# A change to a kernel

A Trainium2 kernel in raw Bass. Each change is traced through the code before it is run; then its result is given, and at the end why.

## The inputs

From the reference program:

~~~python
kernel_name = 'mk_recurrent_d2_jaxref_r8_4ec2f4'
~~~

The reference program's inputs, by name, type and shape:

~~~text
L0_attn_x: float32 [16, 512, 128]
L0_attn_w_att_val: float32 [16, 8, 8]
L0_attn_wv_w: float32 [128, 128]
L0_attn_wv_b: float32 [128]
L0_attn_out_w: float32 [128, 128]
L0_attn_out_b: float32 [128]
L0_ffn_W1: float32 [8, 128, 512]
L0_ffn_W2: float32 [8, 512, 128]
L0_ffn_Wg: float32 [128, 8]
L0_ffn_bg: float32 [8]
L1_attn_wq: float32 [128, 128]
L1_attn_wk: float32 [128, 128]
L1_attn_wv: float32 [128, 128]
L1_attn_wgq: float32 [128, 64]
L1_attn_wgk: float32 [128, 64]
L1_attn_wgv: float32 [128, 64]
L1_attn_r_out_w: float32 [64, 128]
L1_attn_gate_local_w: float32 [16, 8]
L1_attn_gate_remote_w: float32 [16, 8]
L1_attn_w_out: float32 [128, 128]
L1_ffn_wqkv: float32 [2, 128, 1536]
L1_ffn_q_scale: float32 [2, 64]
L1_ffn_k_scale: float32 [2, 64]
L1_ffn_wo: float32 [2, 512, 128]
L1_ffn_ln_g: float32 [2, 128]
L1_ffn_ln_b: float32 [2, 128]
L1_ffn_w1: float32 [2, 128, 682]
L1_ffn_b1: float32 [2, 682]
L1_ffn_w2: float32 [2, 341, 128]
L1_ffn_b2: float32 [2, 128]
~~~

## The kernel

This version passes the check below. Parts that the changes do not touch are left out, as marked.

~~~python
import collections
from contextlib import ExitStack
import numpy as np
import concourse.bass as bass
from concourse import mybir
ALU = mybir.AluOpType
ACT = mybir.ActivationFunctionType
AX = mybir.AxisListType
F32 = mybir.dt.float32
BF16 = mybir.dt.bfloat16
I32 = mybir.dt.int32
P = 128
B, T, E = 16, 512, 128
NT = T // P
H0, D0 = 16, 8
# ... lines 16 to 22 left out
WIN = 32
LH, NL = 8, 64
POOL = T // NL
FH, FD, FW = 8, 64, 64
INNER = FH * FD
HID = int(E * 4 * 2 / 3)
HC = [(c, min(P, HID - c)) for c in range(0, HID, P)]
DEPTH = 2
PAIRS = FH // 2
NW = T // FW
SPLIT = 3
STACK = SPLIT * SPLIT * D0
ROWS = STACK + 2
G = H0 // 4
KEYS = 2 * WIN
WBLOCKS = T // WIN
UNITS = 12
EPS = 1e-5
# ... lines 41 to 49 stand in the diff
LAYER = 89
LAYER_AT = 1
FEED_AT = ((67, 1), (5.8, 0.25))
UNIT = 4.4
FINISH = 11.2
QKV = 8
HEAD_SCALE = float(D0) ** -0.5
QK_SCALE = 8.0
def shape_constants():
# ... lines 59 to 67 left out
    q, k = np.arange(P)[:, None] % FW, np.arange(2 * FW)[None, :]
    band = (k >= q) & (k <= q + FW)
    c["band_q"] = np.where(np.concatenate([band & ((np.arange(P)[:, None] >= FW) | (k >= FW)), band], axis=1), 0.0, MASKED)
    q = np.arange(T)[None, :]
    odd, k = np.arange(P)[:, None] // FW, np.arange(P)[:, None] % FW
    own = q // FW % 2 == odd
    c["band_k"] = np.where(np.where(own, k <= q % FW, (k >= q % FW) & (q >= FW)), 0.0, MASKED)
# ... lines 75 to 79 left out
    head = np.arange(P) // D0
    c["picks"] = np.stack([head % 2 == 0, head % 2 == 1, head % 4 < 2, head % 4 >= 2], axis=1).astype(np.float32)
    c["blocks"] = np.kron(np.eye(H0), np.ones((D0, 1))).astype(np.float32)
# ... lines 83 to 86 left out
    half = np.arange(0, FD, 2, dtype=np.float32)
    freq = np.arange(T, dtype=np.float32)[:, None] * (1.0 / 10000.0 ** (half / FD)).astype(np.float32)
    freq = np.concatenate([freq, freq], axis=1)
    base = (half + 0.4 * FD) / (1.4 * FD)
    scale = base[None, :] ** ((np.arange(T) - T // 2) / float(FW // 2))[:, None]
    scale = np.concatenate([scale, scale], axis=1)
    sign = np.where(np.arange(FD) < FD // 2, -1.0, 1.0)
    rot = np.stack([np.cos(freq) * scale, np.sin(freq) * scale * sign,
                    np.cos(freq) / scale, np.sin(freq) / scale * sign])
    c["rotary"] = rot.reshape(4, NT, P, FD).transpose(2, 0, 1, 3).reshape(P, 4 * T // P * FD).astype(np.float32)
# ... lines 97 to 100 left out
class Banks:
# ... lines 102 to 115 left out
    def brought(self, product, engine):
        return self.outs[product][engine]
# ... lines 118 to 121 left out
        for semaphore, value in self.outs[self.plan[n]].values() if n >= 0 else ():
# ... lines 123 to 130 left out
def in_order(*plans):
    at = [(float(np.interp(slot, *times)), i, n, (product, engines, emptied))
          for i, (times, plan, emptied) in enumerate(plans) for n, (slot, product, engines) in enumerate(plan)]
    return [entry for _, _, _, entry in sorted(at, key=lambda a: a[:3])]
# ... lines 135 to 139 left out
def mixer_kernel(nc, x_in, att_w, wv0T, wv0_b, wo0T, wo0_b, W12, Wg, bg, wq, wk, wv, wgq, wgk, wgv,
# ... lines 141 to 143 left out
    with ctx:
# ... lines 145 to 147 left out
        def sem(name):
            sems.append(ctx.enter_context(nc.semaphore(name)))
            return sems[-1]
# ... lines 151 to 155 left out
        blocks, pick = sb("blocks", [P, H0]), sb("pick", [P, FH, P], BF16)
        att_c, attW = sb("att_c", [P, D0]), sb("attW", [P, E])
# ... lines 158 to 163 left out
        gcol, gateW = sb("gcol", [P, 2]), sb("gateW", [P, 2, H0])
        wqkv_s, wo_s = sb("wqkv_s", [P, DEPTH, 3 * INNER]), sb("wo_s", [P, DEPTH, INNER // P, E])
        w1_s, w2_s = sb("w1_s", [P, DEPTH, 2 * HID]), sb("w2_s", [P, DEPTH, len(HC), E])
        b1_s, b2_s = sb("b1_s", [P, DEPTH, 2, len(HC)]), sb("b2_s", [P, DEPTH, E])
        lng_s, lnb_s = sb("lng_s", [P, DEPTH]), sb("lnb_s", [P, DEPTH])
        qks = sb("qks", [P, DEPTH, 2, FD])
        rotf = sb("rotf", [P, DEPTH, 4, NT, FD])
# ... lines 171 to 175 left out
        V_a = sb("V_a", [P, NT, H0, D0 + 1])
# ... lines 177 to 190 left out
        V_b, V_l = sb("V_b", [P, WBLOCKS, H0 // 2, 2 * (D0 + 1)]), sb("V_l", [P, LH // 2, 2 * (D0 + 1)])
# ... lines 192 to 196 left out
        rem_b, gate_b = sb("rem_b", [P, NT, NL]), sb("gate_b", [P, NT, 2, H0])
# ... lines 198 to 204 left out
        kT = sb("kT", [P, PAIRS, FW + T])
        V_f, V_s = sb("V_f", [P, NT, FH, FD + 1]), sb("V_s", [P, NT, FH, FD + 1])
# ... lines 207 to 219 left out
        used[0] = 0
        oT_f = take_area(INNER // P * T).rearrange("p (c t) -> p c t", t=T)
        gelu_f, u_f = take_area(T), take_area(len(HC) * T).rearrange("p (c t) -> p c t", t=T)
        otok_f = sb("otok_f", [P, 2, NT, P])
        gelu_l, u_l = (gelu_f, prob_b[2]), (tuple(u_f[:, c, :] for c in range(len(HC))), (kq_a[:, 0, :], kq_a[:, 1, :], s_a[:]))
        def scratch(name, shape):
# ... lines 226 to 232 stand in the diff
                last = nc.tensor.transpose(dst[0:n, t * P:(t + 1) * P], src[:, t, :], ident[:])
            last.then_inc(inc, 1)
        def chain(eng, s):
            count = [0]
            def link(ins):
                count[0] += 1
# ... lines 239 to 241 left out
        s_weights, s_setup, s_zeroed = sem("weights"), sem("setup"), sem("zeroed")
        m_early, m_filled, m_x = sem("m_early"), sem("m_filled"), [sem(f"m_x{c}") for c in range(4)]
        m_var, m_rstd, m_xn, m_dve = sem("m_var"), sem("m_rstd"), sem("m_xn"), sem("m_dve")
        m_tposed, m_tout, m_logits = sem("m_tposed"), sem("m_tout"), sem("m_logits")
        m_hot, m_ranks, m_pos, m_sorted = sem("m_hot"), sem("m_ranks"), sem("m_pos"), sem("m_sorted")
        m_w, m_xs, m_ys = ([sem(f"{n}{i}") for i in range(k)] for n, k in (("m_w", 3), ("m_xs", 4), ("m_ys", 2)))
        m_slotT, m_slotT_out, m_hid, m_gelu, m_y, m_y_out = (
            sem(n) for n in ("m_slotT", "m_slotT_out", "m_hid", "m_gelu", "m_y", "m_y_out"))
        rotary = kq_a[:].rearrange("p a t -> p (a t)").rearrange("p (a t d) -> p a t d", a=4, d=FD)
# ... lines 251 to 264 left out
        w_spare = V_f[:].rearrange("p t h c -> p (t h c)")
# ... lines 266 to 283 left out
        with nc.Block() as block:
            @block.sync
            def _(sp):
# ... lines 287 to 294 left out
                zeros, rows = prob_f[:].rearrange("p r t -> p (r t)"), xs_d.rearrange("(p r) f -> p (r f)", p=P)
                fills = range(0, SLOTS * E // P, PR_F * T)
                for at in fills:
                    n = min(PR_F * T, SLOTS * E // P - at)
                    sp.dma_start(rows[:, at:at + n], zeros[:, 0:n]).then_inc(m_filled, 16)
                loads = [(ident_bf[:], consts["ident_bf"]),
# ... lines 301 to 313 left out
                         (Kst_a[STACK:ROWS, :, :, :].rearrange("p r h t -> p (r h t)"), consts["ones_bf"])]
                for l in range(DEPTH):
# ... lines 316 to 327 left out
                sp.dma_start(rotary, consts["rotary"].rearrange("p (a t d) -> p a t d", a=4, d=FD)).then_inc(s_weights, 16)
# ... lines 329 to 428 left out
            def _(act):
                for r in range(B):
# ... lines 431 to 433 left out
                    nc.scalar.activation(kq_a[:, r % 2, :], banks[r % 2][:], ACT.Copy).then_inc(m_tout, 1)
# ... lines 435 to 442 left out
            def _(dve):
# ... lines 444 to 446 left out
                nc.vector.memset(kT[:, :, 0:FW], 0.0)
                nc.vector.memset(V_s[FW:P, 0], 0.0)
# ... lines 449 to 452 left out
                last = nc.vector.memset(V_a[:, :, :, D0:D0 + 1], 1.0)
# ... lines 454 to 456 left out
                for a in range(2):
                    half, one = slice(64 * a, 64 * a + 64), slice((D0 + 1) * a + D0, (D0 + 1) * (a + 1))
# ... lines 459 to 533 left out
                def rotary_tables(l, a):
                    s = qks[:, l, a, :].unsqueeze(1)
                    nc.vector.tensor_tensor(rotf[:, l, 2 * a], rotary[:, 2 * a], s.to_broadcast([P, NT, FD]), ALU.mult)
                    for lo in (0, FD // 2):
                        hi = FD // 2 - lo
# ... lines 539 to 541 left out
                for j in range(NBLK + 2):
                    if j < NBLK:
                        slots_out(j)
                    if j == 8:
                        dve.wait_ge(s_setup, 1)
                        blk = blocks[:].unsqueeze(2).to_broadcast([P, H0, D0])
                        nc.vector.tensor_tensor(attW[:].rearrange("p (h e) -> p h e", e=D0), blk,
                                                att_c[:].unsqueeze(1).to_broadcast([P, H0, D0]), ALU.mult)
                        for g in range(2):
                            nc.vector.tensor_scalar(gateW[:, g, :], blocks[:], gcol[:, g:g + 1], None, ALU.mult)
                    if j in range(10, 10 + 2 * DEPTH):
                        rotary_tables((j - 10) // 2, j % 2)
                    if j >= 2:
                        outputs_out(j - 2)
                nc.vector.memset(V_f[:, :, :, FD:FD + 1], 1.0)
        def engine_sems(p):
            return {e: sem(f"{p}_emptied_by_{e}") for e in ("act", "dve")}
        a_x_in, a_xn, a_split, a_spill = (sem(n) for n in ("a_x_in", "a_xn", "a_split", "a_spill"))
        a_stack = [sem(f"a_stack{g}") for g in range(G)]
        a_mparts, a_mrow = sem("a_mparts"), [sem(f"a_mrow{g}") for g in range(G)]
        a_av, a_og, a_tanh, a_x1 = (sem(n) for n in ("a_av", "a_og", "a_tanh", "a_x1"))
        a_pos, a_y = sem("a_pos"), sem("a_y")
        a_filled, a_emptied = sem("a_filled"), engine_sems("a")
        h_emptied, h_mparts = engine_sems("h"), sem("h_mparts")
        a_dve_step = sem("a_dve_step")
        b_xn, b_pool, b_turned, b_prob, b_av, b_out, b_gate, b_mix = (
            sem(n) for n in ("b_xn", "b_pool", "b_turned", "b_prob", "b_av", "b_out", "b_gate", "b_mix"))
        f_xn_kept, f_x_kept, f_s_kept = sem("f_xn_kept"), sem("f_x_kept"), sem("f_s_kept")
        b_emptied = engine_sems("b")
        f_filled, f_emptied, y_emptied = sem("f_filled"), engine_sems("f"), engine_sems("y")
        f_dve_step = sem("f_dve_step")
        f_var, f_rstd = ([sem(f"{n}{l}") for l in range(DEPTH)] for n in ("f_var", "f_rstd"))
        a_var, a_rstd, b_var, b_rstd = sem("a_var"), sem("a_rstd"), sem("b_var"), sem("b_rstd")
        f_moved, f_sq, f_root, f_rot, f_mparts = (sem(n) for n in ("f_moved", "f_sq", "f_root", "f_rot", "f_mparts"))
        f_wo, f_mid = sem("f_wo"), sem("f_mid")
        f_x, f_w2 = ([sem(f"{n}{l}") for l in range(DEPTH)] for n in ("f_x", "f_w2"))
        f_tanh, f_out, f_stored = sem("f_tanh"), sem("f_out"), sem("f_stored")
        first = [[("first", g, j, t) for j in range(4) for t in range(NT)] for g in range(G)]
        second = [[("second", g, k, j) for k in range(NT) for j in range(4)] for g in range(G)]
        plan_head = [(4.5, "xnT", ["act"]), (6, "xw", ["act"]), (6, "v", ["dve"])]
        plan_head += [(16 + 0.7 * n, f, ["dve"]) for n, f in enumerate(first[0])] + [(29, ("mT", 0), ["act"])]
        plan_a = []
        for g in range(G):
            for n in range(16):
# ... lines 586 to 599 left out
        for l in range(DEPTH):
            s0, half = LAYER_AT + LAYER * l, (plan_x, plan_y)[l]
            for t in range(NT + 2):
                if t >= 2:
                    plan_x += [(s0 + QKV * (t - 2) + 10 + 0.2 * a, ("qkT", l, t - 2, a), ["act"]) for a in range(2)]
                if t < NT:
                    at = s0 + (3 * t if t < 2 else QKV * (t - 2) + 10.5)
                    plan_x += [(at + 0.3 * n, (product, l, t), ["act"]) for n, product in enumerate(("fq", "fk", "fv"))]
                if t >= 2:
                    plan_x += [(s0 + QKV * (t - 2) + 12, ("ffirst", l, t - 2, a), ["dve"]) for a in range(2)]
            plan_x += [(s0 + 39, ("fmT", l), ["act"])]
            for n in range(PAIRS + 2):
                at = s0 + 41 + UNIT * n
                if n < PAIRS:
                    plan_x += [(at, ("fsecond", l, n, a), ["act"]) for a in range(2)]
                if n >= 2:
                    plan_x += [(at + 1.2, ("foT", l, n - 2), ["act"])]
                if 0 < n <= PAIRS:
                    plan_x += [(at + 2 + 0.3 * h, ("fav", l, n - 1, h), ["dve"]) for h in range(2)]
# ... lines 619 to 621 left out
            if l + 1 < DEPTH:
                half += [(feed_slot(l, 21), ("fnext", l), ["act"])]
        def layernorm(at, link, src, dst, stats, mv, rs, inc, var, rstd, count):
# ... lines 625 to 627 left out
            yield at
# ... lines 629 to 632 left out
            yield at + 0.3
# ... lines 634 to 638 left out
        def split(at, link, src, res, parts, inc):
            link(nc.vector.tensor_copy(parts[0], src))
            yield at + 0.1
            link(nc.vector.tensor_tensor(res, src, parts[0], ALU.subtract))
            yield at + 0.2
            link(nc.vector.tensor_copy(parts[1], res))
            yield at + 0.3
            link(nc.vector.tensor_tensor(res, res, parts[1], ALU.subtract))
            yield at + 0.4
            nc.vector.tensor_copy(parts[2], res).then_inc(inc, 1)
        def split_max(link, nmax, mhi, parts, inc):
            link(nc.vector.tensor_copy(mhi, nmax))
# ... lines 651 to 665 stand in the diff
            load_stack(sp, dq_a, dk_a, 4 * g, 4, Qst_a[:, g % RING], Kst_a[:, g % RING], a_stack[g])
        def head_sync(sp, bk, b, after_body):
            yield 0
            if after_body:
                sp.wait_ge(a_x1, 1)
            sp.dma_start(x_a[:], x_in[b, :, :].rearrange("o (n p) f -> p (o n) f", p=P)).then_inc(a_x_in, 16)
            yield 9.5
            sp.wait_ge(a_split, 1)
            spill(sp, parts_a[:, 1], parts_a[:, 0], dq_a, dk_a, a_spill)
            yield 12
            sp.wait_ge(a_spill, SPILLED)
# ... lines 677 to 683 left out
            sp.wait_ge(*bk.brought(("mT", 0), "act"))
            max_to_stack(sp, mT_a[:, 0, :], Qst_a[:, 0], a_mrow[0])
            for landed, count in ((a_stack[0], STACKED), (a_stack[1], STACKED), (a_mrow[0], 16)):
                sp.wait_ge(landed, count)
        def a_sync(sp, bk):
            for g in range(G):
                yield A_GROUP[g] - 1
                if g:
                    sp.wait_ge(*bk.brought(("mT", g), "act"))
# ... lines 693 to 697 left out
        def head_tensor(pe, bk):
# ... lines 699 to 702 left out
            pe.wait_ge(*bk.brought("xnT", "act"))
# ... lines 704 to 708 left out
            for n, f in enumerate(first[0]):
                _, _, j, t = f
                yield 16 + 0.7 * n
                if n == 0:
                    pe.wait_ge(a_stack[0], STACKED)
                nc.tensor.matmul(bk.take(pe, f)[:], Qst_a[0:STACK, 0, j, t * P:(t + 1) * P],
                                 Kst_a[0:STACK, 0, j, :], start=True, stop=True).then_inc(a_filled, 1)
# ... lines 716 to 718 left out
        def a_tensor(pe, bk):
            def first_pass(g, n):
                _, _, j, t = f = first[g][n]
                if n == 0 and g >= RING:
                    pe.wait_ge(a_stack[g], STACKED)
                nc.tensor.matmul(bk.take(pe, f)[:], Qst_a[0:STACK, g % RING, j, t * P:(t + 1) * P],
                                 Kst_a[0:STACK, g % RING, j, :], start=True, stop=True).then_inc(a_filled, 1)
# ... lines 726 to 728 left out
            def values(g, k):
                pe.wait_ge(*bk.brought(("second", g, k, 3), "act"))
# ... lines 731 to 733 left out
                for j in range(4):
                    last = nc.tensor.matmul(acc_a[32 * j:32 * j + D0 + 1, :], V_a[:, k, 4 * g + j, :],
# ... lines 736 to 760 left out
            pe.wait_ge(*bk.brought(("oT", G - 1), "dve"))
            transposes(bk.take(pe, "otokT"), otok_a, inc=a_filled)
            yield A_PROJ + 2
            pe.wait_ge(*bk.brought("otokT", "act"))
# ... lines 765 to 779 left out
        def head_gpsimd(pool):
            yield 1
            pool.wait_ge(a_var, 1)
            nc.gpsimd.tensor_tensor(rs_a[:, 1, :], rs_a[:, 0, :], minus_half[:, 0:NT], ALU.pow).then_inc(a_rstd, 1)
        def head_scalar(act, bk, after_body):
            yield 4.6
            for n, product in enumerate(("xnT", "xw")):
                nc.scalar.activation(kq_a[:, n, :], bk.full(act, product)[:], ACT.Copy).then_inc(h_emptied["act"], 1)
# ... lines 788 to 792 left out
            nc.scalar.activation(mT_a[:, 0, :], bk.full(act, ("mT", 0))[0:8, :], ACT.Copy).then_inc(h_emptied["act"], 1)
        def a_scalar(act, bk):
            def bring(product, dst, func=ACT.Copy, rows=P, **kw):
                nc.scalar.activation(dst, bk.full(act, product)[0:rows, :], func, **kw).then_inc(a_emptied["act"], 1)
            for g in range(G):
# ... lines 798 to 802 left out
                if g + 1 < G:
# ... lines 804 to 806 left out
                    bring(("mT", g + 1), mT_a[:, (g + 1) % 2, :], rows=8)
# ... lines 808 to 811 left out
                nc.scalar.activation(og_a[:], acc_a[:], ACT.Copy).then_inc(a_og, 1)
# ... lines 813 to 818 left out
        def head_vector(dve, bk, link, after_body):
# ... lines 820 to 825 left out
            nc.vector.tensor_tensor(V_a[:, :, :, 0:D0], ps[:].rearrange("p (t h d) -> p t h d", t=NT, d=D0),
                                    bv0[:].rearrange("p (h d) -> p h d", d=D0).unsqueeze(1)
                                    .to_broadcast([P, NT, H0, D0]), ALU.add).then_inc(emptied, 1)
            yield 6.5
            dve.wait_ge(*bk.brought("xw", "act"))
            yield from split(6.5, link, kq_a[:], kq_a[:], [parts_a[:, :, c, :] for c in range(SPLIT)], a_split)
# ... lines 832 to 837 left out
            dve.wait_ge(*bk.brought(first[0][-1], "dve"))
            split_max(link, nmax_a[:, 0], mhi_a[:, 0], [mparts_a[:, 0, :, p, :] for p in range(2)], h_mparts)
        def a_vector(dve, bk, link, beside_f):
# ... lines 841 to 845 left out
            def max_parts(g):
                dve.wait_ge(*bk.brought(first[g][-1], "dve"))
                split_max(link, nmax_a[:, g], mhi_a[:, g], [mparts_a[:, g, :, p, :] for p in range(2)], a_mparts)
            for g in range(G):
# ... lines 850 to 858 left out
                link(nc.vector.reciprocal(rden_a[:], ps[:, :, :, D0]))
                nc.vector.tensor_tensor(otok_a[:, :, 32 * g:32 * g + 32].rearrange("p t (j d) -> p t j d", d=D0),
                                        ps[:, :, :, 0:D0], rden_a[:].unsqueeze(3).to_broadcast([P, NT, 4, D0]),
# ... lines 862 to 877 left out
        def b_sync(sp, bk, beside_f, fk):
            yield 1.3
            sp.wait_ge(*bk.brought("bxnT", "act"))
            if beside_f:
                sp.wait_ge(*fk.made(("fv", 0, NT - 1)))
# ... lines 883 to 886 left out
        def f_sync(sp, fk, after_finish):
            yield feed_slot(1, 9.2) if after_finish else 0
            if after_finish:
                sp.wait_ge(*fk.made(("fnT", 1)))
            sp.dma_start(xn_b[:], xn_n[:]).then_inc(f_xn_kept, 16)
            yield FINISH + 3
            if after_finish:
# ... lines 894 to 904 stand in the diff
            transposes(bk.take(pe, "bxnT"), xn_n, inc=a_filled)
            yield 2
            pe.wait_ge(*bk.brought("bxnT", "act"))
            for n, (product, w) in enumerate((("q", wq_s), ("k", wk_s), ("gq", wgq_s))):
                if n:
                    yield 2 + 0.2 * n
                nc.tensor.matmul(bk.take(pe, product)[0:(NL if n == 2 else P), :], w[:], xnT_b[:, WIN:WIN + T], start=True, stop=True).then_inc(a_filled, 1)
# ... lines 912 to 919 left out
            for i in range(2):
                yield 3 + 0.2 * i
                ps = bk.take(pe, ("bv", i))
                for n in range(WBLOCKS // 2):
                    at = WIN * (WBLOCKS // 2 * i + n)
                    for a in range(2):
                        last = nc.tensor.matmul(ps[64 * a:64 * a + 64, n * 64:(n + 1) * 64], xnT_b[:, at:at + KEYS],
# ... lines 927 to 929 left out
            pe.wait_ge(*bk.brought("q", "act"))
# ... lines 931 to 936 left out
            def latent_scores(t):
                if t == 0:
                    pe.wait_ge(*bk.brought("gkv", "dve"))
# ... lines 940 to 944 left out
            def window_scores(u):
                if u == LH // 2:
                    pe.wait_ge(*bk.brought("k", "dve"))
# ... lines 948 to 954 left out
                for tt in range(2):
                    for j in range(4):
                        for w in range(P // WIN):
                            for m, ps in enumerate(pair):
                                rows, at = slice(64 * i + 32 * m, 64 * i + 32 * m + 32), (2 * tp + tt) * P + WIN * w
                                last = nc.tensor.matmul(ps[WIN * w:WIN * w + WIN, (4 * tt + j) * KEYS:(4 * tt + j + 1) * KEYS],
                                                        qT_b[rows, j % 2, at:at + WIN], kT_b[rows, j // 2, at:at + KEYS],
# ... lines 962 to 970 left out
            def values(u):
                pe.wait_ge(*bk.brought(("bprobT", u), "act"))
                if u == 0:
                    pe.wait_ge(*bk.brought(("bv", 1), "act"))
                    pe.wait_ge(*bk.brought(("bv", 1), "dve"))
                if u >= 2 and u % 2 == 0:
                    pe.wait_ge(b_out, u // 2)
                probT, at = probT_b[u % 2], 72 * (u % 2)
                for n in range(4):
                    for w in range(P // WIN):
                        if u < LH // 2:
                            V = V_l[:, n, :]
                        else:
                            i, tp = divmod((u - LH // 2) // 2, 2)
                            V = V_b[:, 4 * (2 * tp + n // 2) + w, 2 * (2 * i + u % 2) + n % 2, :]
                        last = nc.tensor.matmul(acc_a[WIN * w:WIN * w + WIN, at + 18 * n:at + 18 * n + 18],
                                                probT[:, n * P + WIN * w:n * P + WIN * w + WIN], V,
                                                start=True, stop=True, skip_group_check=True)
                last.then_inc(b_av, 1)
            def remote(n):
# ... lines 991 to 993 left out
                else:
                    pe.wait_ge(*bk.brought("remT", "act"))
# ... lines 996 to 1021 left out
            pe.wait_ge(*bk.brought("mixT", "act"))
# ... lines 1023 to 1026 left out
        def b_scalar(act, bk, beside_f):
            def bring(product, dst, func=ACT.Copy, rows=slice(0, P), cols=slice(0, T), last=True, **kw):
                ins = nc.scalar.activation(dst, bk.full(act, product)[rows, cols], func, **kw)
# ... lines 1030 to 1039 left out
            bring("gq", gq_b, rows=slice(0, NL))
# ... lines 1041 to 1045 left out
            for n in range(UNITS + 3):
                if 1 <= n <= UNITS:
                    yield B_AT + n
                    act.wait_ge(*bk.brought(("bscores", n - 1), "dve"))
# ... lines 1050 to 1056 left out
                if n == 8:
                    yield B_AT + 8.6
                    bring("remT", remT_b, rows=slice(0, NL))
# ... lines 1060 to 1065 left out
        def values_in(ps, i, a, copy):
            half, blk = slice(64 * a, 64 * a + 64), slice(WBLOCKS // 2 * i, WBLOCKS // 2 * (i + 1))
            return copy(V_b[half, blk, :, (D0 + 1) * a:(D0 + 1) * a + D0],
                        ps[half, :].rearrange("p (n c d) -> p n c d", c=H0 // 2, d=D0))
        def b_vector(dve, bk, link, beside_f):
# ... lines 1071 to 1077 left out
            dve.wait_ge(*bk.brought("bxnT", "act"))
# ... lines 1079 to 1089 left out
            for a in range(2):
                half = slice(64 * a, 64 * a + 64)
                last = nc.vector.tensor_copy(V_l[half, :, (D0 + 1) * a:(D0 + 1) * a + D0],
                                             ps[half, NL:NL + 32].rearrange("p (c d) -> p c d", d=D0))
# ... lines 1094 to 1098 left out
            dve.wait_ge(*bk.brought("gates", "act"))
            g2 = gate_b[:].rearrange("p t g h -> p (t g h)")
            nc.vector.tensor_scalar(g2, g2, 0.5, 0.5, ALU.mult, ALU.add).then_inc(b_gate, 1)
            def out_pair(p):
                dve.wait_ge(b_av, 2 * p + 2)
                av = acc_a[:, 0:144].rearrange("p (n c) -> p n c", c=D0 + 1)
                rden = rden_b[:, p % 2, :]
                link(nc.vector.reciprocal(rden, av[:, :, D0]))
                if p < 2:
                    last = nc.vector.tensor_tensor(
                        rem_b[:, 2 * p:2 * p + 2, :].rearrange("p t (h d) -> p (t h) d", d=D0), av[:, :, 0:D0],
                        rden.unsqueeze(2).to_broadcast([P, 16, D0]), ALU.mult)
                else:
                    i, tp = divmod(p - 2, 2)
                    for m in range(2):
                        at, n = 32 * (2 * i + m), slice(8 * m, 8 * m + 8)
                        last = nc.vector.tensor_tensor(
                            loc_b[:, 2 * tp:2 * tp + 2, at:at + 32].rearrange("p t (j d) -> p t j d", d=D0),
                            av[:, n, 0:D0].rearrange("p (t j) d -> p t j d", j=4),
                            rden[:, n].rearrange("p (t j) -> p t j", j=4).unsqueeze(3).to_broadcast([P, 2, 4, D0]), ALU.mult)
                last.then_inc(b_out, 1)
            heads = "p t (h d) -> p t h d"
            def gate(g):
                return gate_b[:, :, g, :].unsqueeze(3).to_broadcast([P, NT, H0, D0])
            for n in range(UNITS + 5):
# ... lines 1124 to 1135 left out
                if n == 9:
                    yield B_AT + 9.7
                    dve.wait_ge(b_gate, 1)
                    nc.vector.tensor_tensor(mix_b[:].rearrange("p (t h d) -> p t h d", t=NT, d=D0),
                                            bk.full(dve, "rproj")[:].rearrange("p (t h d) -> p t h d", t=NT, d=D0),
# ... lines 1141 to 1143 left out
            loc = loc_b.rearrange(heads, d=D0)
            link(nc.vector.tensor_tensor(loc, loc, gate(0), ALU.mult))
            yield B_AT + UNITS + 5.5
            dve.wait_ge(*bk.brought("rproj", "dve"))
            nc.vector.tensor_tensor(mix_b[:], mix_b[:], loc_b.rearrange("p t e -> p (t e)"), ALU.add).then_inc(b_mix, 1)
        def finish_sync(sp, row):
            yield FINISH + 3.5
            sp.wait_ge(f_out, 1)
            sp.dma_start(out[row, :, :].rearrange("o (n p) f -> p (o n) f", p=P), x_f[:]).then_inc(f_stored, 16)
            yield LAYER_AT + DEPTH * LAYER
            sp.wait_ge(f_stored, 16)
        def b_gpsimd(pool):
# ... lines 1156 to 1167 stand in the diff
            yield feed_slot(l, 4)
            pool.wait_ge(f_var[l], 1)
            nc.gpsimd.tensor_tensor(rs_f[:, 1, :], rs_f[:, 0, :], minus_half[:, 0:NT], ALU.pow).then_inc(f_rstd[l], 1)
        def f_tensor(pe, fk, after_finish):
            for l in range(DEPTH):
                s0 = LAYER_AT + LAYER * l
                def queries_keys_T(t):
                    pe.wait_ge(f_rot, NT * l + t + 1)
                    for a in range(2):
                        if a:
                            yield s0 + QKV * t + 10.2
# ... lines 1179 to 1182 left out
                def queries_first(t):
                    pe.wait_ge(*fk.brought(("qkT", l, t, 1), "act"))
# ... lines 1185 to 1188 left out
                    for c in range(PAIRS):
                        for w in range(2):
                            for a, ps in enumerate(heads):
                                d, out_q = slice(FD * a, FD * a + FD), slice(FW * w, FW * w + FW)
                                q0 = t * P + FW * w
                                last = nc.tensor.matmul(ps[out_q, c * P:(c + 1) * P], qT[d, c, q0:q0 + FW], kT[d, c, q0:q0 + 2 * FW],
# ... lines 1195 to 1197 left out
                for t in range(NT + 2):
                    if t >= 2:
                        yield s0 + QKV * (t - 2) + 10
                        yield from queries_keys_T(t - 2)
                    if t < NT:
                        at = s0 + (3 * t if t < 2 else QKV * (t - 2) + 10.5)
                        yield at
                        if l and t == 0:
                            pe.wait_ge(*fk.brought(("fnext", l - 1), "act"))
                        for n, product in enumerate(("fq", "fk", "fv")):
                            if n:
                                yield at + 0.3 * n
                            nc.tensor.matmul(fk.take(pe, (product, l, t))[:], (hT if l == 0 else hT_f)[:, t * P:(t + 1) * P],
                                             wqkv_s[:, l, n * INNER:(n + 1) * INNER], start=True, stop=True).then_inc(f_filled, 1)
                    if t >= 2:
                        yield s0 + QKV * (t - 2) + 12
                        queries_first(t - 2)
                yield s0 + 39
                pe.wait_ge(f_mparts, l + 1)
                transposes(fk.take(pe, ("fmT", l)), mparts_f[:].rearrange("p t a h -> p t (a h)"), 2 * FH, f_filled)
                def keys_first(c):
                    if c == 0:
                        pe.wait_ge(*fk.brought(("fmT", l), "act"))
# ... lines 1221 to 1223 left out
                        nc.tensor.matmul(ps[:], pick[:, 2 * c + a, :], mT_f[:], start=False, stop=False, skip_group_check=True)
                    for w in range(NW):
                        for a, ps in enumerate(heads):
                            d, q = slice(FD * a, FD * a + FD), slice(FW * w, min(FW * w + 2 * FW, T))
                            out_k = slice(FW * (w % 2), FW * (w % 2) + FW)
                            last = nc.tensor.matmul(ps[out_k, q], kT[d, c, FW * (w + 1):FW * (w + 2)], qT[d, c, q],
                                                    start=False, stop=True, skip_group_check=True)
                            if w == NW - 1:
# ... lines 1232 to 1238 stand in the diff
                            yield s0 + 41 + UNIT * (c + 1) + 2.3
                        ps = fk.take(pe, ("fav", l, c, half))
                        for tt in range(2):
                            for a in range(2):
                                n, t = 2 * tt + a, 2 * half + tt
                                for w, V in enumerate((V_s, V_f)):
                                    q0 = t * P + FW * w
                                    last = nc.tensor.matmul(ps[FW * w:FW * w + FW, n * (FD + 1):(n + 1) * (FD + 1)],
                                                            prob_f[:, 2 * (c % 2) + a, q0:q0 + FW], V[:, t, 2 * c + a, :],
                                                            start=True, stop=True, skip_group_check=True)
                        last.then_inc(f_filled, 1)
                def projected(c):
                    pe.wait_ge(*fk.brought(("foT", l, c), "act"))
# ... lines 1252 to 1257 left out
                for n in range(PAIRS + 2):
# ... lines 1259 to 1261 left out
                    if n >= 2:
                        yield s0 + 41 + UNIT * n + 1.2
                        pe.wait_ge(*fk.brought(("fav", l, n - 2, 1), "dve"))
# ... lines 1265 to 1271 left out
                if l + 1 < DEPTH:
# ... lines 1273 to 1278 left out
        def feed_tensor(pe, fk, l):
# ... lines 1280 to 1282 left out
            pe.wait_ge(*fk.brought(("fx", l), "act"))
            transposes(fk.take(pe, ("fback", l)), hT_f[:].rearrange("p (t q) -> p t q", q=P), inc=f_filled)
            yield feed_slot(l, 9)
            pe.wait_ge(*fk.brought(("fback", l), "dve"))
            transposes(fk.take(pe, ("fnT", l)), xn_b, inc=f_filled)
            for c, (c0, n) in enumerate(HC):
                yield feed_slot(l, 11 + 2 * c)
                if c == 0:
                    pe.wait_ge(*fk.brought(("fnT", l), "dve"))
# ... lines 1292 to 1296 left out
            for c, (c0, n) in enumerate(HC):
                yield feed_slot(l, 15.6 + 2 * c)
                pe.wait_ge(*fk.brought(("fa", l, c), "dve"))
# ... lines 1300 to 1307 left out
        def f_bring(act, fk, emptied):
            def bring(product, dst, func=ACT.Copy, rows=slice(0, P), cols=slice(0, T), last=True, **kw):
                ins = nc.scalar.activation(dst, fk.full(act, product)[rows, cols], func, **kw)
                if last:
                    ins.then_inc(emptied["act"], 1)
            def shifted(product):
                bring(product, hT_f[0:64, :], rows=slice(0, 64), last=False)
                bring(product, hT_f[64:P, 1:T], rows=slice(64, P), cols=slice(0, T - 1))
            return bring, shifted
        def f_scalar(act, fk):
            bring, shifted = f_bring(act, fk, f_emptied)
            for l in range(DEPTH):
                s0 = LAYER_AT + LAYER * l
                def queries_keys_T(t):
                    ps = fk.full(act, ("qkT", l, t, 0))
                    nc.scalar.activation(qT[:, :, t * P:(t + 1) * P], ps[:].rearrange("p (c q) -> p c q", q=P), ACT.Copy)\
                        .then_inc(f_emptied["act"], 1)
                    yield s0 + QKV * t + 10.2
                    ps = fk.full(act, ("qkT", l, t, 1))
                    nc.scalar.activation(kT[:, :, FW + t * P:FW + (t + 1) * P], ps[:].rearrange("p (c q) -> p c q", q=P), ACT.Copy)\
                        .then_inc(f_emptied["act"], 1)
                for t in range(NT + 2):
                    if t >= 2:
                        yield s0 + QKV * (t - 2) + 10
                        yield from queries_keys_T(t - 2)
                    if t < NT:
                        at = s0 + (3 * t if t < 2 else QKV * (t - 2) + 10.5)
                        yield at
                        n = NT * l + t
                        if n >= 2:
                            act.wait_ge(f_sq, n - 1)
                            act.wait_ge(*fk.made(("qkT", (n - 2) // NT, (n - 2) % NT, 1)))
                        for a, product in enumerate(("fq", "fk")):
                            if a:
                                yield at + 0.4
                            bring((product, l, t), sq[:, t % 2, a, :], ACT.Square, last=False)
                            yield at + 0.2 + 0.4 * a
                            bring((product, l, t), qk_raw[:, t % 2, a, :])
                        yield at + 0.8
                        ps = fk.full(act, ("fv", l, t))
                        nc.scalar.activation(V_f[:, t, :, 0:FD], ps[:].rearrange("p (h d) -> p h d", d=FD), ACT.Copy)\
                            .then_inc(f_emptied["act"], 1)
                yield s0 + 39
                bring(("fmT", l), mT_f[0:2 * FH, :], rows=slice(0, 2 * FH))
                for n in range(PAIRS + 2):
                    yield s0 + 41 + UNIT * n
                    if n < PAIRS:
                        if n >= 2:
                            act.wait_ge(*fk.made(("fav", l, n - 2, 1)))
                        for a in range(2):
                            if a:
                                yield s0 + 41 + UNIT * n + 0.6
# ... lines 1360 to 1363 left out
                if l + 1 < DEPTH:
# ... lines 1365 to 1367 left out
        def feed_scalar(act, fk, l):
            emptied = (f_emptied, y_emptied)[l]
# ... lines 1370 to 1372 left out
            for c, (c0, n) in enumerate(HC):
                yield feed_slot(l, 11 + 2 * c)
                if c:
                    act.wait_ge(*fk.brought(("fa", l, c - 1), "dve"))
# ... lines 1377 to 1389 left out
        def f_vector(dve, fk, link, after_finish):
            emptied = f_emptied["dve"]
            flat = "p t e -> p (t e)"
            for l in range(DEPTH):
                s0 = LAYER_AT + LAYER * l
                def highest(t, at):
                    for a in range(2):
                        yield at + 0.2 * a
# ... lines 1398 to 1400 left out
                for t in range(NT):
                    yield s0 + QKV * t + 3
                    n = NT * l + t
                    raw = qk_raw[:, t % 2]
                    dve.wait_ge(*fk.brought(("fk", l, t), "act"))
                    link(nc.vector.tensor_reduce(out=ss[:, t % 2], in_=sq[:, t % 2].rearrange("p a (h d) -> p (a h) d", d=FD),
                                                 op=ALU.add, axis=AX.X))
                    nc.vector.tensor_scalar(ss[:, t % 2], ss[:, t % 2], 1e-24, None, ALU.max).then_inc(f_sq, 1)
                    for a in range(2):
                        yield s0 + QKV * t + 3.5 + 0.5 * a
                        last = nc.vector.tensor_tensor(
                            turned[:, a].rearrange("p c (h d) -> p c h d", d=FD),
                            raw[:, a].rearrange("p (h d) -> p h d", d=FD).unsqueeze(1).to_broadcast([P, 2, FH, FD]),
                            rotf[:, l, 2 * a:2 * a + 2, t, :].unsqueeze(2).to_broadcast([P, 2, FH, FD]), ALU.mult)
                    link(last)
                    cos, sin = (turned[:, :, c].rearrange("p a (h d) -> p a h d", d=FD) for c in range(2))
                    for lo in (0, FD // 2):
                        yield s0 + QKV * t + 4.5 + lo / FD
                        hi = FD // 2 - lo
                        last = nc.vector.tensor_tensor(cos[:, :, :, lo:lo + 32], cos[:, :, :, lo:lo + 32], sin[:, :, :, hi:hi + 32], ALU.add)
                    link(last)
                    if t:
                        yield from highest(t - 1, s0 + QKV * t + 8)
                    yield s0 + QKV * t + 9
                    dve.wait_ge(f_root, n + 1)
                    nc.vector.tensor_tensor(raw.rearrange("p a (h d) -> p a h d", d=FD), cos,
                                            rn[:, t % 2].rearrange("p (a h) -> p a h", a=2).unsqueeze(3)
                                            .to_broadcast([P, 2, FH, FD]), ALU.mult).then_inc(f_rot, 1)
                yield from highest(NT - 1, s0 + QKV * NT + 5)
                yield s0 + 38
                dve.wait_ge(*fk.brought(("ffirst", l, NT - 1, 1), "dve"))
                split_max(link, nmax_f[:], mhi_f[:], [mparts_f[:, :, p, :] for p in range(2)], f_mparts)
                for c in range(PAIRS):
# ... lines 1434 to 1436 left out
                    for half in range(2):
# ... lines 1438 to 1440 left out
                        ps = fk.full(dve, ("fav", l, c, half))[:, 0:4 * (FD + 1)].rearrange(heads, t=2, a=2)
                        link(nc.vector.reciprocal(rden_f[:, half], ps[:, :, :, FD]))
                        nc.vector.tensor_tensor(otok_f[:, c % 2, 2 * half:2 * half + 2, :].rearrange("p t (a d) -> p t a d", a=2),
                                                ps[:, :, :, 0:FD], rden_f[:, half].unsqueeze(3).to_broadcast([P, 2, 2, FD]),
                                                ALU.mult).then_inc(emptied, 1)
                    dve.wait_ge(*fk.brought(("fav", l, c, 1), "dve"))
# ... lines 1447 to 1454 left out
                if l + 1 < DEPTH:
                    yield from feed_vector(dve, fk, link, l)
        def feed_vector(dve, fk, link, l):
            emptied = (f_emptied, y_emptied)[l]["dve"]
# ... lines 1459 to 1466 left out
            for c, (c0, n) in enumerate(HC):
                yield feed_slot(l, 12 + 2 * c)
                dve.wait_ge(*fk.brought(("fg", l, c), "act"))
# ... lines 1470 to 1481 left out
        def iteration(row_a, row_next, row_f, row_done):
            body, head, ffn, finish = (row is not None for row in (row_a, row_next, row_f, row_done))
            plans = ((body, A_TIMES, plan_a, a_emptied), (body, B_TIMES, plan_b, b_emptied), (head, H_TIMES, plan_head, h_emptied))
            bk = Banks(banks[0:3], a_filled, in_order(*(plan for given, *plan in plans if given)))
            fk = Banks(banks[4:7], f_filled, in_order(*((F_AT["tensor"], plan, emptied) for given, plan, emptied in
                                                         ((ffn, plan_x, f_emptied), (finish, plan_y, y_emptied)) if given)))
            def streams(*sets):
                merge(*(timed(times, stream) for given, times, stream in sets if given))
            with nc.Block() as block:
                @block.sync
                def _(sp):
                    streams((body, A_TIMES, a_sync(sp, bk)), (body, B_TIMES, b_sync(sp, bk, ffn, fk)),
                            (head, H_TIMES, head_sync(sp, bk, row_next, body)),
                            (ffn, F_AT["sync"], f_sync(sp, fk, finish)), (finish, F_AT["sync"], finish_sync(sp, row_done)))
# ... lines 1496 to 1502 stand in the diff
                            (head, H_TIMES, head_tensor(pe, bk)), (ffn, F_AT["tensor"], f_tensor(pe, fk, finish)), (finish, F_AT["tensor"], feed_tensor(pe, fk, 1)))
                @block.scalar
                def _(act):
                    streams((body, A_TIMES, a_scalar(act, bk)), (body, B_TIMES, b_scalar(act, bk, ffn)),
                            (head, H_TIMES, head_scalar(act, bk, body)), (ffn, F_AT["scalar"], f_scalar(act, fk)),
                            (finish, F_AT["scalar"], feed_scalar(act, fk, 1)), (finish, F_AT["scalar"], finish_scalar(act)))
                @block.vector
                def _(dve):
                    link_a, link_f = chain(dve, a_dve_step), chain(dve, f_dve_step)
                    streams((body, A_TIMES, a_vector(dve, bk, link_a, ffn)), (body, B_TIMES, b_vector(dve, bk, link_a, ffn)),
                            (head, H_TIMES, head_vector(dve, bk, link_a, body)), (ffn, F_AT["vector"], f_vector(dve, fk, link_f, finish)),
                            (finish, F_AT["vector"], feed_vector(dve, fk, link_f, 1)), (finish, F_AT["vector"], finish_vector(dve, link_f)))
# ... lines 1515 to 1531 left out
def kernel(**inputs):
# ... lines 1533 to 1537 left out
    for n, heads in (("wv", H0), ("wgv", LH)):
        laid[n] = a[f"L1_attn_{n}"].reshape(E, heads // 2, 2, D0).transpose(0, 2, 1, 3).reshape(E, heads * D0)
# ... lines 1540 to 1554 left out
~~~

## The check

Each version is built for the chip and then run in the instruction-level simulator with its race detector on. The run must end, and the outputs must be finite and agree with the reference within bounds. A version can fail by a data race, a semaphore race, a deadlock, NaN or inf, wrong values, a read of memory that it has not written, or a refusal by the build. The simulator fills memory that was never written with NaN and refuses most reads of bytes that still belong to an earlier tile.

## Change 1, to the kernel above

~~~diff
--- before.py
+++ after.py
@@ -41,9 +41,9 @@
 MASKED = -1e30
 A_PROJ, A_END = 108, 112
 A_GROUP = (15, 37, 60, 84)
-A_TIMES = ((14, 15, 106, 113), (1, 2, 105, 115))
-B_TIMES = ((0, 1, 4, 5, 17, 25), (117, 126, 139, 142, 166, 185))
-H_TIMES = ((0, 30), (118, 195))
+A_TIMES = ((14, 15, 106, 113), (3.2, 3.7, 102.3, 103.4))
+B_TIMES = ((0, 1, 4, 5, 17, 25), (121.6, 126, 135.3, 142, 166, 185))
+H_TIMES = ((0, 30), (122.1, 195.9))
 FEED = ((0, 180), (0, 296))
 F_AT = {"sync": FEED, "gpsimd": FEED, "tensor": FEED, "scalar": FEED, "vector": FEED}
 B_AT = 5
@@ -226,7 +226,7 @@
             return nc.dram_tensor(name, shape, BF16, kind="Internal").ap()
         xs_d = nc.dram_tensor("xs_d", [SLOTS, E], F32, kind="Internal").ap()
         ys_d = nc.dram_tensor("ys_d", [SLOTS, E], F32, kind="Internal").ap()
-        dq_a, dk_a = scratch("dq_a", [H0, SPLIT, D0, SPLIT, T]), scratch("dk_a", [H0, SPLIT, D0, SPLIT, T])
+        dq_a, dk_a = scratch("dq_a", [H0, 2 * SPLIT - 1, D0, T]), scratch("dk_a", [H0, SPLIT, D0, T])
         acc_a, acc_b = banks[3], banks[7]
         def transposes(dst, src, n=E, inc=None):
             for t in range(NT):
@@ -651,15 +651,17 @@
             nc.vector.tensor_copy(parts[0], mhi)
             nc.vector.tensor_tensor(parts[1], nmax, mhi, ALU.subtract).then_inc(inc, 1)
         def spill(sp, parts_q, parts_k, dq, dk, s):
+            for c in range(2 * SPLIT - 1):
+                sp.dma_start(dq[:, c], parts_q[:, c % SPLIT, :]).then_inc(s, 16)
+                if c < SPLIT:
+                    sp.dma_start(dk[:, c], parts_k[:, c, :]).then_inc(s, 16)
+        SPILLED, STACKED = (3 * SPLIT - 1) * 16, 2 * SPLIT * 16
+        def load_stack(sp, dq, dk, h, n, Qst, Kst, s):
+            rows = SPLIT * D0
+            q_rows, k_rows = (d[h:h + n].rearrange("h c d t -> (c d) h t") for d in (dq, dk))
             for i in range(SPLIT):
-                sp.dma_start(dq[:, i, :, 0:SPLIT - i, :], parts_q[:, i:SPLIT, :]).then_inc(s, 16)
-                if i:
-                    sp.dma_start(dq[:, i, :, SPLIT - i:SPLIT, :], parts_q[:, 0:i, :]).then_inc(s, 16)
-                sp.dma_start(dk[:, i], parts_k).then_inc(s, 16)
-        SPILLED, STACKED = 8 * 16, 2 * 16
-        def load_stack(sp, dq, dk, h, n, Qst, Kst, s):
-            for stack, d in ((Qst, dq), (Kst, dk)):
-                sp.dma_start(stack[0:STACK], d[h:h + n].rearrange("h i d c t -> (i d c) h t")).then_inc(s, 16)
+                sp.dma_start(Qst[rows * i:rows * i + rows], q_rows[D0 * i:D0 * i + rows]).then_inc(s, 16)
+                sp.dma_start(Kst[rows * i:rows * i + rows], k_rows).then_inc(s, 16)
         def max_to_stack(sp, mT, Qst, landed):
             sp.dma_start(Qst[STACK:ROWS, :, :], mT).then_inc(landed, 16)
         def a_stack_load(sp, g):
@@ -894,11 +896,6 @@
                 sp.wait_ge(f_out, 1)
             sp.dma_start(x_b[:], x1_a[:]).then_inc(f_x_kept, 16)
             sp.dma_start(s_b[:], s_n[:]).then_inc(f_s_kept, 16)
-            for l in range(DEPTH):
-                yield LAYER_AT + LAYER * l + QKV + 13
-                sp.wait_ge(*fk.brought(("fv", l, NT - 1), "act"))
-                sp.dma_start(V_s[0:FW], V_f[0:FW]).then_inc(f_moved, 16)
-                sp.dma_start(V_s[FW:P, 1:NT], V_f[FW:P, 0:NT - 1]).then_inc(f_moved, 16)
         def b_tensor(pe, bk):
             yield 1
             pe.wait_ge(b_xn, 1)
@@ -1156,12 +1153,16 @@
             yield 0.5
             pool.wait_ge(b_var, 1)
             nc.gpsimd.tensor_tensor(rs_b[:, 1, :], rs_b[:, 0, :], minus_half[:, 0:NT], ALU.pow).then_inc(b_rstd, 1)
-        def f_gpsimd(pool):
+        def f_gpsimd(pool, fk):
             for l in range(DEPTH):
                 for t in range(NT):
                     yield LAYER_AT + LAYER * l + QKV * t + 4
                     pool.wait_ge(f_sq, NT * l + t + 1)
                     nc.gpsimd.tensor_tensor(rn[:, t % 2], ss[:, t % 2], minus_half[:], ALU.pow).then_inc(f_root, 1)
+                yield LAYER_AT + LAYER * l + 29
+                pool.wait_ge(*fk.brought(("fv", l, NT - 1), "act"))
+                nc.gpsimd.tensor_copy(V_s[0:FW], V_f[0:FW])
+                nc.gpsimd.tensor_copy(V_s[FW:P, 1:NT], V_f[FW:P, 0:NT - 1]).then_inc(f_moved, 1)
                 if l == 0:
                     yield from feed_gpsimd(pool, 0)
         def feed_gpsimd(pool, l):
@@ -1232,7 +1233,7 @@
                                 last.then_inc(f_filled, 1)
                 def values_f(c):
                     if c == 0:
-                        pe.wait_ge(f_moved, 32 * (l + 1))
+                        pe.wait_ge(f_moved, l + 1)
                     pe.wait_ge(*fk.brought(("fsecond", l, c, 1), "act"))
                     for half in range(2):
                         if half:
@@ -1496,7 +1497,7 @@
                 @block.gpsimd
                 def _(pool):
                     streams((body, A_TIMES, a_gpsimd(pool, row_a)), (body, B_TIMES, b_gpsimd(pool)),
-                            (head, H_TIMES, head_gpsimd(pool)), (ffn, F_AT["gpsimd"], f_gpsimd(pool)), (finish, F_AT["gpsimd"], feed_gpsimd(pool, 1)))
+                            (head, H_TIMES, head_gpsimd(pool)), (ffn, F_AT["gpsimd"], f_gpsimd(pool, fk)), (finish, F_AT["gpsimd"], feed_gpsimd(pool, 1)))
                 @block.tensor
                 def _(pe):
                     streams((body, A_TIMES, a_tensor(pe, bk)), (body, B_TIMES, b_tensor(pe, bk)),
~~~

### Trace

1. The diff in order.
- A_TIMES, B_TIMES and H_TIMES change, so the merge of the A, B and head streams on every queue changes, as does the order in which `bk` hands out `banks[0:3]`.
- `dq_a` becomes [16, 5, 8, 512] and `dk_a` becomes [16, 3, 8, 512], both BF16 in DRAM.
- `spill` and `load_stack` use new layouts, and STACKED changes from 32 to 96.
- `f_sync` loses the two V_s DMAs per layer and the wait before them.
- `f_gpsimd` gains `fk`, one wait and two copies V_f to V_s. `f_moved` now steps by 1.
- `values_f` waits for `l + 1`, and the call passes `fk`.

2. Spill shapes. `parts_a[:, :, c, :]` in the split call gives `parts_a[:, 1]` the shape [128, 3, 512], so `parts_q[:, c % SPLIT, :]` is [128, 512]. The destination `dq[:, c]` is [16, 8, 512], which is the same 65536 elements. Partition p = 8h + d lands at head h, row d. The old code paired [16, 8, k, T] with [128, k, T], the same kind of split of the partition dimension.

3. Spill count. c = 0, 1, 2 issue two DMAs each, and c = 3, 4 issue one each, which makes 8. SPILLED = (9 - 1) * 16 = 128, the old value. `sp.wait_ge(a_spill, SPILLED)` therefore needs every DMA to land, which is the condition the Trainium skill's DMA page sets for a DMA reading what another wrote.

4. Does the stack still hold matching rows? `q_rows` is 40 rows (c d), each of stride 512 in DRAM, and `k_rows` is 24 rows.
- i = 0: Q rows 0..23 hold parts 0, 1, 2.
- i = 1: source rows 8..31 hold c = 1, 2, 3, meaning parts 1, 2, 0.
- i = 2: source rows 16..39 hold c = 2, 3, 4, meaning parts 2, 0, 1, and 40 is exactly the extent.
- K rows are parts 0, 1, 2 each time.

The old order within a block was (d c), with Q part (c + i) % 3 against K part c. The new order is (c d) for both. The contraction covers the same nine pairs for every d, so only the summation order differs. Rows 0..71 are all written, and 72..73 stay with the max rows and ones.

5. Stack semaphore. Three trips of two DMAs give 6 * 16 = 96 = `2 * SPLIT * 16`. The printed waits on `a_stack[0]`, `a_stack[1]` and `a_stack[g]` all use STACKED. Each group has its own semaphore and every wait asks for the full total, so no partial completion can satisfy it. Partition starts 24 and 48 belong to DMA operands, not to compute operands, and the matmul still reads `[0:STACK]` from partition 0.

6. Can the next row's spill overwrite `dq` while a group of this row is still being read? Tensor waits for `a_stack[g]` before the first pass of groups beyond the ring, and `head_sync` waits `a_x1` after the body. `a_x1` closes the projection, which follows all groups. The spill comes after that wait on the same queue, so this closes through tensor and back to sync.

7. The V_s copy: legality. V_f and V_s are SBUF tiles [128, 4, 8, 65]. The first copy covers partitions 0..63. The second covers 64..127 with source t = 0..2 and destination t = 1..3, on the same partitions. GpSimd may access SBUF, and neither copy touches PSUM. The ones column comes from the setup memset of V_f, and `V_s[FW:P, 0]` was zeroed in setup and stays untouched.

8. Is V_f complete when Pool reads it? The wait is for `("fv", l, NT - 1)` brought by act. Scalar writes t = 0, 1, 2, 3 in order, each incrementing the same counter, and the Trainium skill's PSUM page calls that queue strict FIFO. All four slices are covered.

9. The first copy carries no increment. Does `f_moved` at l + 1 cover it? The GpSimd page warns that consecutive Pool instructions are no barrier between cores. Partitions 0..63 belong to cores 0..3 and the second copy belongs to cores 4..7. The same page says completion needs all eight cores, and an idle core still answers. Each core takes its queue in order, so cores 0..3 answer for copy two only after finishing copy one. The increment therefore covers both, and the second copy reads nothing that the first wrote.

10. Write after read. Does layer 1's copy hit V_s while `fav` of layer 0 reads it? The layer 1 `fv` matmul follows those matmuls on tensor, and matmuls complete in program order. Scalar evacuates `fv`, then Pool passes. In the other direction, scalar rewrites V_f for layer 1 only after tensor has passed `f_moved` 1. Both directions close. Between iterations there is a block boundary, while the lines that clear semaphores are left out. With increments of 1 and waits of 1 and 2, the counts match within one iteration.

11. Pool deadlock. The new wait stands at s0 + 29, after the t = 3 `f_root` at s0 + 28. Scalar's `fv` 3 is at s0 + 18.5 + 0.8. That `f_root` already needed `fk` 3, brought just ahead of `fv` 3 on scalar, and no later Pool result is needed for it. For l = 0 the clock is 30 * 296/180 = 49.3; for l = 1 it is 195.7. Tensor consumes from s0 + 41 + 4.4 + 2 onward. The wait cannot close a cycle.

12. Waits lost on sync. The removed waits were at slots 22 and 111. `b_sync` keeps its own `fk.made(("fv", 0, NT - 1))`, head loads wait for `a_x1` and `a_split`, and `finish_sync` waits for `f_out`. No printed DMA leaned on the lost ones.

13. The clocks. A now ends near 103.4 and B starts at 121.6, against 115 and 117, so A and B still do not interleave. B and head do: B slots 1, 2, 3, 3.2, 4 map to 126, 129.1, 132.2, 132.8, 135.3. Head 4.5 maps to 133.2 (was 129.6), head 6 to 136.9 and head 16 to 161.5. So `xnT` now follows `("bv", 1)` instead of preceding `q`.

14. Does that order cycle? The bank plan is sorted with the same tables that merge the queues, and there are three banks. `xnT` needs the product three places earlier emptied, which is at or before the gkv/bv group. Scalar's head copy at slot 4.6 maps to 133.4, later than `bv` 0 at 132.2. Even if it falls before the `bv` 1 copy, `xnT` does not need that bank. `xw` and `v` at 136.9 need banks whose copies lie several units earlier. Head's `a_x1` comes from A at about 103. The exact evacuation slots of B are in left-out lines, so a small risk remains there.

15. Do early A slots, now 3.2 instead of 1, collide with finish? `u_l` uses `kq_a` and `s_a` early in the block. Head rewrites `kq_a` at 133, far later, and A moves later at the start. Lines guarding `s_a` are left out and are not changed by the diff.

16. Weighing. Layout and counts agree, and the V_s move is ordered on both sides. The riskiest new access is the first, unsignalled Pool copy into V_s, closed by the `then_inc(f_moved, 1)` on the copy behind it. The residual danger is a deadlock, or an order held only by queue position, from the new B/head merge, and the printed lines show none. The forecast is a pass.

Verdict before the run: it passes the check (chance of passing: 80 in 100).

### Result

The version failed with a data race.

~~~text
RaceCondition: Serialization hazard (Pool instruction with Q7 core 4 reading SBUF partitions 64-79 then Pool instruction with Q7 core 0 reading SBUF partitions 64-79): the earlier instruction completes at semaphore $153 >= 64 and engine Pool has only waited for $153 >= 0 when the current instruction issues; two Q7 cores both reading, or both writing, the same 16 SBUF partitions at the same time can corrupt data and hang the Pool engine (seen on trn2 hardware). Make the Pool engine wait for the earlier instruction's completion before it issues the current one.
Earlier instruction:
I-4495 :  PL DMACopy out=[dt.float32@y_a_set+384:[[512, 128], [1, 128]]] in=[dt.float32@ys_d_set:[[128, 9984], [1, 128]], dt.int32@pos_row_set+3:[[4, 128], [1, 1]], R[Pool_last_index_4493]] queue=qPoolDynamic mode=Copy oob_is_err=True cce_op=AluOpType.bypass single_packet=False ant_dge_precooked=False  update:S[a_y]+=16
Current instruction:
I-4506 :  PL TensorCopy out=[dt.float32@V_s_set+133640:[[2080, 64], [1, 1560]]] in=[dt.float32@V_f_set+133120:[[2080, 64], [1, 1560]]]  update:S[f_moved]++1
~~~

## Trying a fix

Steps 7 and 9 accepted both V_s copies, and step 9 gave the second one cores 4..7. The message contradicts that. The gather I-4495 reads `pos_row` partitions 64-79 on Q7 core 4. It completes at `$153 >= 64`, which is the fourth +16 on `a_y`, and Pool has waited only for 0. I-4506 is `nc.gpsimd.tensor_copy(V_s[FW:P, 1:NT], V_f[FW:P, 0:NT - 1])`. A Pool compute instruction counts its cores from the operand's start partition, so at 64 core 0 reads 64-79. That added line is the fault. The 128-partition `ALU.pow` instructions on both sides of it map those partitions the same clashing way. A repair must keep Pool compute operands starting at partition 0, or fence the copy against every Pool neighbour in which a different core also reads, or also writes, the same 16 partitions. Such neighbours include left-out lines, and `a_y` presumably never rises without a body. A DMA from sync for the upper half alone needs no Pool fence. The lower copy uses cores 0..3 on their own partitions and stays.

~~~diff
--- before.py
+++ after.py
@@ -574,5 +574,5 @@
         a_var, a_rstd, b_var, b_rstd = sem("a_var"), sem("a_rstd"), sem("b_var"), sem("b_rstd")
         f_moved, f_sq, f_root, f_rot, f_mparts = (sem(n) for n in ("f_moved", "f_sq", "f_root", "f_rot", "f_mparts"))
-        f_wo, f_mid = sem("f_wo"), sem("f_mid")
+        f_wo, f_mid, f_upper = sem("f_wo"), sem("f_mid"), sem("f_upper")
         f_x, f_w2 = ([sem(f"{n}{l}") for l in range(DEPTH)] for n in ("f_x", "f_w2"))
         f_tanh, f_out, f_stored = sem("f_tanh"), sem("f_out"), sem("f_stored")
@@ -897,4 +897,8 @@
             sp.dma_start(x_b[:], x1_a[:]).then_inc(f_x_kept, 16)
             sp.dma_start(s_b[:], s_n[:]).then_inc(f_s_kept, 16)
+            for l in range(DEPTH):
+                yield LAYER_AT + LAYER * l + QKV + 13
+                sp.wait_ge(*fk.brought(("fv", l, NT - 1), "act"))
+                sp.dma_start(V_s[FW:P, 1:NT], V_f[FW:P, 0:NT - 1]).then_inc(f_upper, 16)
         def b_tensor(pe, bk):
             yield 1
@@ -1162,6 +1166,5 @@
                 yield LAYER_AT + LAYER * l + 29
                 pool.wait_ge(*fk.brought(("fv", l, NT - 1), "act"))
-                nc.gpsimd.tensor_copy(V_s[0:FW], V_f[0:FW])
-                nc.gpsimd.tensor_copy(V_s[FW:P, 1:NT], V_f[FW:P, 0:NT - 1]).then_inc(f_moved, 1)
+                nc.gpsimd.tensor_copy(V_s[0:FW], V_f[0:FW]).then_inc(f_moved, 1)
                 if l == 0:
                     yield from feed_gpsimd(pool, 0)
@@ -1235,4 +1238,5 @@
                     if c == 0:
                         pe.wait_ge(f_moved, l + 1)
+                        pe.wait_ge(f_upper, 16 * (l + 1))
                     pe.wait_ge(*fk.brought(("fsecond", l, c, 1), "act"))
                     for half in range(2):
~~~

No printed Pool compute instruction starts at partition 64 any more, so core 0 no longer meets core 4 there. Tensor waits for the lower copy through `f_moved` and for the upper DMA through `f_upper`, at 16 and 32. The sync wait falls at clocks 36 and 182.5, after scalar's `fv` at about 33 and 180, so a cycle is unlikely. What remains is the extra semaphore, its left-out clearing, and a second fault from the new clocks that the race hid. Chance of passing: 83 in 100.

The patched version passed the check.

The pass bears out the named line and shows no second fault; the patched version was not run on a chip. The patch cures the fault by taking the upper copy off Pool. It gives up that half of the planned move and puts a wait back on sync. The clash with the powers was not run alone, and the remark on `a_y` without a body guesses at left-out lines. No other printed place needs mending.

## Why change 1 failed

The deciding rule comes from the message: two Q7 cores that both read, or both write, one group of 16 partitions need a wait or an explicit drain by Pool between their instructions, though no bytes overlap. The GPSIMD page supplies the related fact that consecutive Pool instructions do not hold the cores together. Before the change, DMAs from sync filled `V_s`. The hazard is real on trn2: a chip could corrupt data or hang.

The trace in hindsight. Step 9 went wrong: "Partitions 0..63 belong to cores 0..3 and the second copy belongs to cores 4..7." That applied the start-0 map to an operand starting at `FW` = 64. Its conclusion, that one increment covers both copies, still holds, since cores 0..3 do both. Step 7 checked the copies for memory and partitions but not for which core reads them.

No step compared the upper copy with its Pool neighbours other than the lower copy. One was in print: `nc.gpsimd.tensor_tensor(rn[:, t % 2], ss[:, t % 2], minus_half[:], ALU.pow)`. The one wait that `f_gpsimd` puts between its last trip and the copies is on `fv`, which does not show that power complete. Step 16 chose the first copy as the riskiest access and cleared it, and the patched version keeps it on Pool. The trace named no second fault, and the passing run showed none.

To carry over. When work moves onto Pool with an operand that does not start at partition 0, count the Q7 cores from that start. Then check that Pool has waited for each earlier Pool instruction, gathers included, in which a different core also reads, or also writes, the same 16 partitions. Make the same check for the Pool instructions that follow.
